# A change to a kernel

A Trainium2 kernel in raw Bass. Each change is traced through the code before it is run; then its result is given, and at the end why.

## The inputs

The reference program's inputs, by name, type and shape:

~~~text
x: float32 [2, 2048, 512]
cond_1024: float32 [2, 512]
L0_cond_weight: float32 [512, 512]
L0_attn_w_qkv: float32 [512, 1536]
L0_attn_w_out: float32 [512, 512]
L0_cond2_Wx: float32 [512, 512]
L0_cond2_Wh: float32 [512, 512]
L0_cond2_b: float32 [512]
L0_ffn_W1: float32 [512, 2048]
L0_ffn_b1: float32 [2048]
L0_ffn_W2: float32 [2048, 512]
L0_ffn_b2: float32 [512]
~~~

## The kernel

This version passes the check below. Parts that the changes do not touch are left out, as marked.

~~~python
from contextlib import ExitStack
import concourse.bass as bass
from concourse import mybir
P = 128
F32 = mybir.dt.float32
F32R = mybir.dt.float32r
I32 = mybir.dt.int32
I8 = mybir.dt.int8
ALU = mybir.AluOpType
ACT = mybir.ActivationFunctionType
AX_X = mybir.AxisListType.X
NEG_INF = -1e30
EPS = 1e-8
STATE_TOLERANCE = 2.0 ** -17
KB = 1024
SPLIT = ("xT", "x1T", "cT", "q", "k", "oT")
SBUF_FROM, SBUF_TO = 16512, 229344
class Item:
    def __init__(self, name):
        self.name, self.use, self.split = name, None, None
        self.kind, self.w = name.rstrip("_")[:-1], int(name.rstrip("_")[-1])
class Plan:
# ... lines 23 to 25 left out
        self.last = False
        use, split = use0, split0
        for s, row in enumerate(self.slots):
# ... lines 29 to 35 left out
def block_kernel(nc, x, cond, w_cond, w_qkv, w_out, w_x, w_h, b_h, w1, b1, w2, b2, out):
    B, L, D = x.shape
    DC = D // P
    HEAD = 32
    GH = P // HEAD
    WIN = P
    TT = 2 * WIN
    BLK = TT // WIN
    NT = B * L // TT
    TPB = NT // B
    RUN = 32
    COLS = B * L // RUN
    CPB = COLS // B
    CPT = TT // RUN
    MAX_SWEEPS = CPB + 1
    F = w1.shape[1]
    FC = F // P
    TS = 4
    NF = RUN // TS
    HR = 4
    assert COLS == P and D == 512 and WIN == P and TPB % 2 == 0
    SCALE = float(HEAD) ** -0.5
    COND_SCALE = float(D) ** -0.5
    UNITS = BLK * DC
    x_tiles = x.rearrange("b l d -> (b l) d").rearrange("(n q p) d -> n p q d", q=BLK, p=P)
    out_by_run = out.rearrange("b l d -> (b l) d").rearrange("(p t) d -> p t d", t=RUN)
    residual = nc.dram_tensor("residual", (B * L, D), F32, kind="Internal").ap()
    res_tiles = residual.rearrange("(n q p) d -> n p q d", q=BLK, p=P)
    res_by_run = residual.rearrange("(p t) d -> p t d", t=RUN)
    xp_dram = nc.dram_tensor("xp_dram", (NT, P, DC * TT), F32, kind="Internal").ap()
    h_dram = nc.dram_tensor("h_dram", (RUN, P, DC * COLS), F32, kind="Internal").ap()
    def put(name, shape, at, dt=F32):
        n = 4
        for d in shape[1:]:
            n *= d
        assert SBUF_FROM + at + n <= SBUF_TO, (name, at + n)
        return nc.alloc_sbuf_tensor_at(name, shape, dt, offset=SBUF_FROM + at), at + n
    def pair(name, shape, at):
        hi, at = put(name + "_hi", shape, at, F32R)
        lo, at = put(name + "_lo", shape, at, F32R)
        return (hi, lo), at
    R1, R2 = 0, 64 * KB
    w_cond_s, a = pair("w_cond", [P, DC, D], R1)
    w_qkv_s, a = pair("w_qkv", [P, DC, 3 * D], a)
    assert a == R2
    w_out_s, a = pair("w_out", [P, DC, D], R2)
    w_x_s, a = pair("w_x", [P, DC, D], a)
    x_nat = [None, None]
    x_nat[0], a = put("x_nat0", [P, BLK, D], a)
    x_nat[1], a = put("x_nat1", [P, BLK, D], a)
    x1_nat, a = put("x1_nat", [P, BLK, D], a)
    xT, a = pair("xT", [P, DC, TT], a)
    cT_at = a
    cT, a = pair("cT", [P, DC, TT], a)
    k_at = a
    kT, a = pair("kT", [P, DC, 4, P], a)
    v_nat, a = put("v_nat", [P, 4, D], a)
    q_one, a = pair("q_one", [P, GH, DC, TT], a)
    own_at = a
    own_T, prev_T, probs = [], [], []
    for group, name, n in ((own_T, "own_T", 2), (prev_T, "prev_T", 2), (probs, "probs", 4)):
        if group is probs:
            probs_at = a
        for i in range(n):
            t, a = put(f"{name}{i}", [P, GH, P], a)
            group.append(t)
    stage_k, stage_v, stage_own, stage_probs = (put(name, [P, DC, D], at)[0] for name, at in (
        ("stage_k", k_at), ("stage_v", k_at + 4 * DC * D), ("stage_own", own_at), ("stage_probs", probs_at)))
    oT, a = pair("oT", [P, DC, P], a)
    ident, a = put("ident", [P, P], a)
    own_mask, a = put("own_mask", [P, P], a)
    prev_mask, a = put("prev_mask", [P, P], a)
    xp_stage, a = put("xp_stage", [P, DC, TT], a)
    mix_end = a
    w_sq = (x1_nat, xp_stage)
# ... lines 111 to 167 left out
    with ExitStack() as ctx:
        def sem(name):
            return ctx.enter_context(nc.semaphore(name))
        ps = ctx.enter_context(nc.psum_tensor("ps", [P, 8, 512], F32))
# ... lines 172 to 175 left out
        w_in = [sem(f"w_in{i}") for i in range(6)]
# ... lines 177 to 181 left out
        setup_gps = sem("setup_gps")
# ... lines 183 to 189 left out
        split_hi = sem("split_hi")
# ... lines 191 to 226 left out
        relu_done = sem("relu_done")
        hid_hi = sem("hid_hi")
        hid_split = sem("hid_split")
        hid_used = sem("hid_used")
        y_full = sem("y_full")
        y_ready = sem("y_ready")
        res_back = sem("res_back")
        res_b2 = sem("res_b2")
        y_stored = [sem("y_stored0"), sem("y_stored1")]
        SET_IDENT, SET_Q, SET_ALL = 10, 12, 14
        parts = [(stage_probs, w_cond, w_cond_s, 0), (stage_k, w_qkv, w_qkv_s, D), (stage_own, w_qkv, w_qkv_s, 0),
                 (stage_v, w_qkv, w_qkv_s, 2 * D), (stage_probs, w_out, w_out_s, 0), (stage_own, w_x, w_x_s, 0)]
        parts = [(src[:, :, :], w.rearrange("(c p) n -> p c n", p=P)[:, :, at:at + D],
                  [t[:, :, at:at + D] for t in dst]) for src, w, dst, at in parts]
        STAGED_AFTER = {4: 1, 5: 3}
        WEIGHTS = len(parts)
        LAG_T, LAG_V = 4, 5
        CREDIT = 4
        SLOTS = UNITS + LAG_V
        FL = 2
        H_AT = 12
        MID = [["v1_", "x1T0", "x1T1"], [], ["xp0"], ["xp1"], ["xT0", "xT1"], ["cT0"], ["cT1"], ["k0"],
               ["oT0", "k1"], ["q0"], ["q1"], ["out0"], ["oT1", "v0", "out1"]]
        FIRST = [["xT0", "xT1"], ["cT0"], ["cT1"], [], ["k0"], ["k1"], [], [],
                 ["oT0", "q0"], ["q1"], [], ["out0"], ["oT1", "v0", "out1"]]
        ENDING = [["v1_", "x1T0", "x1T1"], [], ["xp0"], [], [], ["xp1"], [], [],
                  ["oT0"], ["out0"], [], [], ["oT1", "out1"], ["x1T0_", "x1T1_"], ["xp0_", "xp1_"]]
        BEFORE = [["xT0", "xT1"], ["cT0", "cT1"], ["k0", "k1"], ["q0", "q1"], ["v0", "v1"]]
        TURNS = ("xT", "x1T")
        before = Plan(BEFORE, 0, 0, 0, 0)
        first = Plan(FIRST, 0, 0, before.uses, before.splits)
        mid = Plan(MID, 0, 0, 0, 0)
        USE0 = before.uses + first.uses - mid.uses
        SPLIT0 = before.splits + first.splits - mid.splits
        assert mid.uses % 2 == 0 and len(MID) == len(FIRST) == SLOTS
        def plan_of(n, kind):
            if kind == "first":
                return first
            plan = Plan(ENDING if kind == "last" else MID, n * (mid.uses // 2), n * mid.splits, USE0, SPLIT0)
            plan.last = kind == "last"
            return plan
        def steps_before(n, half):
            return n * 2 * UNITS + half * (DC + 1)
        def emptied(eng, plan, name):
            use = plan.items[name].use
            eng.wait_ge(work_empty[use % 2], 1 + plan.rounds + use // 2 + 1)
        def last_emptied(eng, plan):
            use = plan.use0 - 1
            eng.wait_ge(work_empty[use % 2], 1 + plan.rounds + use // 2 + 1)
        def all_tiles(eng, tile):
            tile(0, 0, "first", 0)
            with eng.Fori(0, (NT - 2) // 2) as it:
                tile(it * 2 + 1, 1, "mid", it + 1)
                tile(it * 2 + 2, 0, "mid", it + 1)
            tile(NT - 1, 1, "last", NT // 2)
        def scores_of(par, u):
            all_s = score_bank[u % 2].rearrange("p b (h k) -> p (b h) k", h=2)
            first, second = all_s[:, :, 0:P], all_s[:, :, P:2 * P]
            return (all_s, second, first) if par == 0 and u < DC else (all_s, first, second)
        LAST = plan_of(NT - 1, "last")
        block = ctx.enter_context(nc.Block())
        @block.sync
        def _(sp):
# ... lines 290 to 292 left out
                sp.sem_inc(h_out[j], 16)
            for i in range(2):
                sp.sem_inc(y_stored[i], 16)
            sp.dma_start(x_nat[0][:, :, :], x_tiles[0]).then_inc(x_in[0], 16)
            for i in range(4):
                sp.dma_start(parts[i][0], parts[i][1]).then_inc(w_in[i], 16)
            sp.dma_start(x_nat[1][:, :, :], x_tiles[1]).then_inc(x_in[1], 16)
            for i in range(4, WEIGHTS):
                sp.wait_ge(w_lo, STAGED_AFTER[i])
                sp.dma_start(parts[i][0], parts[i][1]).then_inc(w_in[i], 16)
            def store_xp(plan, name, n):
                emptied(sp, plan, name)
                sp.dma_start(xp_dram[bass.ds(n, 1)].rearrange("n p f -> (n p) f"),
                             xp_stage[:, :, :].rearrange("p c t -> p (c t)")).then_inc(xp_out, 16)
            def tile(n, par, kind, load):
                plan = plan_of(n, kind)
                if kind == "mid":
                    store_xp(plan, "xp1", n - 1)
                emptied(sp, plan, "out1")
                sp.dma_start(res_tiles[bass.ds(n, 1)].rearrange("n p q d -> (n p) q d"), x1_nat[:, :, :])\
                    .then_inc(res_out, 16)
                if load:
                    sp.dma_start(x_nat[par][:, :, :], x_tiles[bass.ds(n + 2, 1)].rearrange("n p q d -> (n p) q d"))\
                        .then_inc(x_in[par], 16)
            tile(0, 0, "first", True)
            with sp.Fori(0, (NT - 4) // 2) as it:
                tile(it * 2 + 1, 1, "mid", True)
                tile(it * 2 + 2, 0, "mid", True)
            tile(NT - 3, 1, "mid", True)
            tile(NT - 2, 0, "mid", False)
            sp.wait_ge(work_full, LAST.first_use + LAST.items["v1_"].use + 1)
            def load_xp(n):
                sp.dma_start(xp[:, :, n * CPT:(n + 1) * CPT, :],
                             xp_dram[n].rearrange("p (c n t) -> p c n t", c=DC, t=RUN)).then_inc(xp_in, 16)
            sp.dma_start(w_h_sb[:, :, :], w_h.rearrange("(c p) n -> p c n", p=P)).then_inc(w_h_in, 16)
            sp.wait_ge(xp_out, 16 + 16 * (NT - 2))
            for n in range(NT - 2):
                load_xp(n)
            tile(NT - 1, 1, "last", False)
            sp.wait_ge(res_out, 16 + 16 * NT)
            def load_h(n, signal):
                sp.dma_start(h_in_sb[:, :, :, :].rearrange("p t c n -> p t (c n)"),
                             h_dram[bass.ds(n * TS, TS)].rearrange("t p f -> p t f")).then_inc(signal, 16)
# ... lines 336 to 339 left out
            with sp.While(lambda: sp.snap(again)):
                s = sp.snap(sweep, min_val=0, max_val=MAX_SWEEPS)
                def store_states(tr):
                    for j in range(HR):
                        t = tr * HR + j
                        sp.wait_ge(h_done, DC + (s * RUN + t + 1) * DC)
                        sp.dma_start(h_dram[bass.ds(t, 1)].rearrange("t p f -> (t p) f"),
                                     states[:, j, :, :].rearrange("p c n -> p (c n)")).then_inc(h_out[j], 16)
                EARLY = 5
# ... lines 349 to 360 left out
            sp.wait_ge(scan_over, 1)
            def ffn_tile(n, first, last):
                if first:
                    sp.wait_ge(w2_lo, FC)
                sp.wait_ge(y_ready, 1 + n * TS)
                sp.dma_start(res_in[:, :, :], res_by_run[:, bass.ds(n * TS, TS), :]).then_inc(res_back, 16)
                if not last:
                    sp.wait_ge(h_lo, n + 1)
                    load_h(n + 1, h_in)
                for q in range(TS):
                    sp.wait_ge(y_ready, 1 + n * TS + q + 1)
                    sp.dma_start(out_by_run[:, bass.ds(n * TS + q, 1), :].rearrange("p t d -> p (t d)"), y_out[q % 2][:, :])\
                        .then_inc(y_stored[q % 2], 16)
            ffn_tile(0, True, False)
            with sp.Fori(0, (NF - 2) // 2) as it:
                ffn_tile(it * 2 + 1, False, False)
                ffn_tile(it * 2 + 2, False, False)
            ffn_tile(NF - 1, False, True)
            for i in range(2):
                sp.wait_ge(y_stored[i], 16 + 16 * NF * TS // 2)
        @block.gpsimd
        def _(gp):
            nc.gpsimd.memset(ident[:, :], 0.0).then_inc(setup_gps, 1)
            nc.gpsimd.memset(own_mask[:, :], 1.0).then_inc(setup_gps, 1)
            nc.gpsimd.memset(prev_mask[:, :], 1.0).then_inc(setup_gps, 1)
            nc.gpsimd.memset(own_pred[:, :], 1).then_inc(setup_gps, 1)
            nc.gpsimd.memset(ones[:, :], 1.0).then_inc(setup_gps, 1)
            nc.gpsimd.memset(v_nat[:, 3, :], 0.0).then_inc(setup_gps, 1)
            gp.wait_ge(setup_gps, 6)
            nc.gpsimd.affine_select(out=ident[:, :], in_=ident[:, :], compare_op=ALU.not_equal, fill=1.0,
                                    base=0, pattern=[[-1, P]], channel_multiplier=1).then_inc(setup_gps, 1)
            nc.gpsimd.affine_select(out=own_mask[:, :], in_=own_mask[:, :], compare_op=ALU.is_ge, fill=0.0,
                                    base=0, pattern=[[1, P]], channel_multiplier=-1).then_inc(setup_gps, 1)
            nc.gpsimd.affine_select(out=prev_mask[:, :], in_=prev_mask[:, :], compare_op=ALU.is_ge, fill=0.0,
                                    base=-1, pattern=[[-1, P]], channel_multiplier=1).then_inc(setup_gps, 1)
            nc.gpsimd.affine_select(out=own_pred[:, :], in_=own_pred[:, :], compare_op=ALU.is_ge, fill=0,
                                    base=0, pattern=[[-1, P]], channel_multiplier=1).then_inc(setup_gps, 1)
            for t in q_one:
                nc.gpsimd.memset(t[:, :, :, :].bitcast(F32), 0.0).then_inc(setup_gps, 1)
            gp.wait_ge(w_lo, 4)
            for t in kT:
                nc.gpsimd.memset(t[:, :, 3, :].bitcast(F32), 0.0).then_inc(setup_gps, 1)
            def tile(n, par, kind, half):
                for u in range(UNITS):
                    gp.wait_ge(inv_ready, n * UNITS + u + 1)
                    nc.gpsimd.tensor_tensor(probs[u % 4][:, :, :], probs[u % 4][:, :, :],
                                            row_inv[:, u % 4, :].unsqueeze(2).to_broadcast([P, GH, P]),
                                            ALU.mult).then_inc(norm_done, 1)
            all_tiles(gp, tile)
# ... lines 410 to 417 left out
            for k in range(DC):
                gp.wait_ge(w1_in[k % 2], 16 * (k // 2 + 1))
                nc.gpsimd.tensor_copy(w1_s[0][:, k, :], w1_stage[k % 2][:, :]).then_inc(w1_hi, 1)
                gp.wait_ge(w1_hi, k + 1)
                nc.gpsimd.tensor_tensor(w1_s[1][:, k, :], w1_stage[k % 2][:, :], w1_s[0][:, k, :].bitcast(F32),
                                        ALU.subtract).then_inc(w1_lo, 1)
                if k + 2 < DC:
                    gp.wait_ge(w1_lo, k + 1)
                    gp.dma_start(w1_stage[k % 2][:, :], w1[(k + 2) * P:(k + 3) * P, :]).then_inc(w1_in[k % 2], 16)
            for m in range(FC):
                gp.wait_ge(w2_hi, m + 1)
                nc.gpsimd.tensor_tensor(w2_s[1][:, m, :], w2_stage[m][:, :], w2_s[0][:, m, :].bitcast(F32),
                                        ALU.subtract).then_inc(w2_lo, 1)
            gp.wait_ge(b2_in, 16)
            with gp.Fori(0, NF) as n:
                gp.wait_ge(res_back, (n + 1) * 16)
                nc.gpsimd.tensor_tensor(res_in[:, :, :], res_in[:, :, :],
                                        b2_rows[:, :].unsqueeze(1).to_broadcast([P, TS, D]), ALU.add).then_inc(res_b2, 1)
        @block.scalar
        def _(act):
            for b in range(B):
                act.dma_start(cond_T[:, :, b], cond[b].rearrange("(c p) -> p c", p=P),
                              allow_slow_non_contiguous=True).then_inc(cond_in, 16)
            act.dma_start(bh_T[:, :], b_h.rearrange("(c p) -> p c", p=P), allow_slow_non_contiguous=True).then_inc(biases_in, 16)
            act.dma_start(b1_T[:, :], b1.rearrange("(c p) -> p c", p=P), allow_slow_non_contiguous=True).then_inc(biases_in, 16)
            act.nop().then_inc(exp_done, CREDIT)
            act.nop().then_inc(h_done, DC)
            act.nop().then_inc(relu_done, 4)
            def w_part(i):
                act.wait_ge(w_in[i], 16)
                nc.scalar.activation(parts[i][2][0], parts[i][0], ACT.Copy).then_inc(w_hi, 1)
            w_part(0)
            act.wait_ge(setup_dve, 3)
            nc.scalar.activation(demod[:, :, :], ys[:, :, :], ACT.Sqrt).then_inc(setup_act, 1)
            def full(plan, item):
                act.wait_ge(work_full, plan.first_use + item.use + 1)
            def emit(plan, item, n, par):
                name, w = item.kind, item.w
                if name == "oT":
                    act.wait_ge(pv_done, CREDIT + n * UNITS + (w + 1) * DC)
                    nc.scalar.activation(oT[0][:, :, :], o_bank, ACT.Copy).then_inc(split_hi, 1)
                    return
                if name == "out":
                    return
                full(plan, item)
                bank = work_bank[item.use % 2]
                if name == "xT":
                    for j in range(2):
                        last = nc.scalar.activation(xT[0][:, 2 * w + j, :], bank[:, j * TT:(j + 1) * TT], ACT.Copy,
                                                    scale=ys_now[:, 2 * w + j:2 * w + j + 1])
                    last.then_inc(split_hi, 1)
                elif name == "cT":
                    for j in range(2):
                        last = nc.scalar.activation(cT[0][:, 2 * w + j, :], bank[:, j * TT:(j + 1) * TT], ACT.Copy,
                                                    scale=demod_now[:, 2 * w + j:2 * w + j + 1])
                    last.then_inc(split_hi, 1)
                elif name == "x1T":
                    nc.scalar.activation(xT[0][:, 2 * w:2 * w + 2, :], bank.rearrange("p (c t) -> p c t", c=2),
                                         ACT.Copy).then_inc(split_hi, 1)
                elif name == "q":
                    for r in range(GH):
                        rows = slice(r * HEAD, (r + 1) * HEAD)
                        last = nc.scalar.activation(q_one[0][rows, r, 2 * w:2 * w + 2, :],
                                                    bank[rows, :].rearrange("p (g t) -> p g t", g=2), ACT.Copy)
                    last.then_inc(split_hi, 1)
                elif name == "k":
                    nc.scalar.activation(kT[0][:, 2 * w:2 * w + 2, 2 * par:2 * par + 2, :],
                                         bank.rearrange("p (g s t) -> p g s t", g=2, s=2), ACT.Copy)\
                        .then_inc(split_hi, 1)
                elif name == "v":
                    nc.scalar.activation(v_nat[:, 2 * par + w, :], bank, ACT.Copy).then_inc(work_empty[item.use % 2], 1)
                elif name == "xp":
                    if w == 0 and not plan.last:
                        act.wait_ge(xp_out, 16 * n)
                    for j in range(2):
                        c = 2 * w + j
                        if plan.last:
                            k = NT - 1 if item.name[-1] == "_" else NT - 2
                            dst = xp[:, c, k * CPT:(k + 1) * CPT, :].rearrange("p n t -> p (n t)")
                        else:
                            dst = xp_stage[:, c, :]
                        last = nc.scalar.activation(dst, bank[:, j * TT:(j + 1) * TT], ACT.Identity,
                                                    bias=bh_T[:, c:c + 1])
                    last.then_inc(work_empty[item.use % 2], 1)
            act.wait_ge(now_set, 1)
            act.wait_ge(biases_in, 32)
            for i, row in enumerate(before.slots):
                if i == 2:
                    for part in (1, 2, 3):
                        w_part(part)
                    act.wait_ge(w_lo, 4)
                if i == 3:
                    act.wait_ge(setup_gps, SET_Q)
                for item in row:
                    emit(before, item, 0, 0)
            w_part(4)
            w_part(5)
            act.wait_ge(setup_gps, SET_ALL)
            def tile(n, par, kind, half):
                plan = plan_of(n, kind)
                for s in range(len(plan.slots)):
                    row = plan.slots[s]
                    if kind != "last" and s == plan.items["xT0"].slot:
                        act.wait_ge(now_set, n + 2)
                    if row and row[0].name[:2] == "oT":
                        emit(plan, row[0], n, par)
                        row = row[1:]
                    if s > 0 or kind == "first":
                        for item in row:
                            if item.kind in TURNS:
                                emit(plan, item, n, 1 - par)
                        row = [item for item in row if item.kind not in TURNS]
                    if s < UNITS:
                        U = n * UNITS + s
                        act.wait_ge(max_ready, U + 1)
                        act.wait_ge(turn_done, CREDIT + U + 1 - 4)
                        for r in range(GH):
                            last = nc.scalar.activation(
                                probs[s % 4][:, r, :], scores_of(par, s)[1][:, r, :], ACT.Exp,
                                bias=neg_max[:, s % 4, r:r + 1], scale=SCALE, accum_out=row_sum[:, s % 4, r:r + 1])
                        last.then_inc(exp_done, 1)
                    for item in row:
                        emit(plan, item, n, par if item.name == "v1_" else 1 - par)
            all_tiles(act, tile)
            act.wait_ge(flag_ready, 1)
# ... lines 543 to 545 left out
            with act.While(lambda: act.snap(again)):
                s = act.snap(sweep, min_val=0, max_val=MAX_SWEEPS)
                with act.Fori(0, RUN // HR) as tr:
                    for j in range(HR):
                        G = s * RUN + tr * HR + j
# ... lines 551 to 557 left out
            act.wait_ge(scan_over, 1)
            def h_part(n, par, first=False):
                if not first:
                    act.wait_ge(h_in, n * 16)
                nc.scalar.activation(h_s[par][0][:, :, :, :].rearrange("p t c n -> p (t c n)"),
                                     h_in_sb[:, :, :, :].rearrange("p t c n -> p (t c n)"), ACT.Copy).then_inc(h_hi, 1)
            def ffn_tile(n, par, first, last):
                for m in range(FC):
                    if first and m < FC // 2:
                        if m == 0:
                            act.wait_ge(w2_in, 16 * FC)
                        for c in (2 * m, 2 * m + 1):
                            nc.scalar.activation(w2_s[0][:, c, :], w2_stage[c][:, :], ACT.Copy).then_inc(w2_hi, 1)
                    act.wait_ge(hid_full, n * FC + m + 1)
                    act.wait_ge(hid_split, 2 + n * FC + m - 1)
# ... lines 573 to 585 left out
        def _(dve):
            step = [0]
            def then(ins):
                step[0] += 1
                ins.then_inc(setup_dve, 1)
                dve.wait_ge(setup_dve, step[0])
# ... lines 592 to 600 left out
            nc.vector.memset(before_tile[:, :], 0.0)
            dve.wait_ge(w_in[0], 16)
            for i, sq in enumerate(w_sq):
                half = stage_probs[:, 2 * i:2 * i + 2, :].rearrange("p a b -> p (a b)")
# ... lines 605 to 609 left out
            def w_rest(i):
                dve.wait_ge(w_hi, i + 1)
                nc.vector.tensor_tensor(parts[i][2][1], parts[i][0], parts[i][2][0].bitcast(F32),
                                        ALU.subtract).then_inc(w_lo, 1)
            w_rest(0)
            dve.wait_ge(setup_pe, 1)
# ... lines 616 to 626 left out
            def lo_part(plan, item, n, par):
                name, w = item.kind, item.w
                if name == "out":
                    dve.wait_ge(work_full, plan.first_use + item.use + 1)
                    if w == 0:
                        dve.wait_ge(res_out, 16 + n * 16)
                    nc.vector.tensor_tensor(x1_nat[:, w, :], work_bank[item.use % 2], x_nat[par][:, w, :], ALU.add)\
                        .then_inc(work_empty[item.use % 2], 1)
                    return
                if item.split is None:
                    return
                dve.wait_ge(split_hi, plan.first_split + item.split + 1)
                if name == "oT":
                    nc.vector.tensor_tensor(oT[1][:, :, :], o_bank, oT[0][:, :, :].bitcast(F32), ALU.subtract)\
                        .then_inc(o_ready, 1)
                    return
                bank = work_bank[item.use % 2]
                if name == "x1T":
                    last = nc.vector.tensor_tensor(xT[1][:, 2 * w:2 * w + 2, :], bank.rearrange("p (c t) -> p c t", c=2),
                                                   xT[0][:, 2 * w:2 * w + 2, :].bitcast(F32), ALU.subtract)
                elif name == "q":
                    for r in range(GH):
                        rows = slice(r * HEAD, (r + 1) * HEAD)
                        last = nc.vector.tensor_tensor(q_one[1][rows, r, 2 * w:2 * w + 2, :],
                                                       bank[rows, :].rearrange("p (g t) -> p g t", g=2),
                                                       q_one[0][rows, r, 2 * w:2 * w + 2, :].bitcast(F32), ALU.subtract)
                elif name == "k":
                    last = nc.vector.tensor_tensor(kT[1][:, 2 * w:2 * w + 2, 2 * par:2 * par + 2, :],
                                                   bank.rearrange("p (g s t) -> p g s t", g=2, s=2),
                                                   kT[0][:, 2 * w:2 * w + 2, 2 * par:2 * par + 2, :].bitcast(F32),
                                                   ALU.subtract)
                else:
                    dst, factor = (xT, ys_now) if name == "xT" else (cT, demod_now)
                    for j in range(2):
                        c = 2 * w + j
                        last = nc.vector.scalar_tensor_tensor(
                            out=dst[1][:, c, :], in0=bank[:, j * TT:(j + 1) * TT], scalar=factor[:, c:c + 1],
                            in1=dst[0][:, c, :].bitcast(F32), op0=ALU.mult, op1=ALU.subtract)
                last.then_inc(work_empty[item.use % 2], 1)
            for i, row in enumerate(before.slots):
                if i == 2:
                    for part in (1, 2, 3):
                        w_rest(part)
                if i == 3:
                    dve.wait_ge(setup_gps, SET_Q)
                for item in row:
                    lo_part(before, item, 0, 0)
            w_rest(4)
            w_rest(5)
            dve.wait_ge(setup_gps, SET_ALL)
            def tile(n, par, kind, half):
                plan = plan_of(n, kind)
                count = [0]
                def own(ins):
                    count[0] += 1
                    ins.then_inc(dve_step, 1)
                    dve.wait_ge(dve_step, steps_before(n, half) + count[0])
                if par == 0:
                    own(nc.vector.tensor_copy(before_now[:, :], before_tile[:, bass.ds(half, 1)]))
                def max_of(u):
                    dve.wait_ge(scores_done, n * UNITS + u + 1)
                    _, prev, own_s = scores_of(par, u)
                    if par == 0 and u < DC:
                        own(nc.vector.tensor_scalar(prev, prev, before_now[:, 0:1], None, ALU.add))
                    dve.sem_inc(select_gate, 1)
                    own(nc.vector.copy_predicated(prev, own_pred[:, :].unsqueeze(1).to_broadcast([P, GH, P]), own_s))
                    own(nc.vector.reduce_max(row_max[:, u % 4, :], prev, AX_X))
                    nc.vector.tensor_scalar(neg_max[:, u % 4, :], row_max[:, u % 4, :], -SCALE, None, ALU.mult)\
                        .then_inc(max_ready, 1)
                def invert(u):
                    dve.wait_ge(exp_done, CREDIT + n * UNITS + u + 1)
                    nc.vector.reciprocal(row_inv[:, u % 4, :], row_sum[:, u % 4, :]).then_inc(inv_ready, 1)
                def mask(u):
                    dve.wait_ge(turn_done, CREDIT + n * UNITS + u + 1)
                    dve.wait_ge(pv_done, CREDIT + n * UNITS + u - 1)
                    nc.vector.tensor_tensor(own_T[u % 2][:, :, :], turn_bank,
                                            own_mask[:, :].unsqueeze(1).to_broadcast([P, GH, P]), ALU.mult)
                    nc.vector.tensor_tensor(prev_T[u % 2][:, :, :], turn_bank,
                                            prev_mask[:, :].unsqueeze(1).to_broadcast([P, GH, P]), ALU.mult)\
                        .then_inc(masked, 1)
                for s in range(len(plan.slots)):
# ... lines 708 to 741 left out
            with dve.While(lambda: dve.snap(again)):
                s = dve.snap(sweep, min_val=0, max_val=MAX_SWEEPS)
                with dve.Fori(0, RUN // HR) as tr:
                    for j in range(HR):
                        G = s * RUN + tr * HR + j
# ... lines 747 to 752 left out
                STEPS = B + 4
                ends = states[:, HR - 1, :, :]
                dve.wait_ge(h_done, DC + (s + 1) * RUN * DC)
                for b in range(B):
                    lo = b * CPB
                    nc.vector.tensor_tensor(drift[:, :, lo:lo + CPB - 1], ends[:, :, lo:lo + CPB - 1],
                                            starts[:, :, lo + 1:lo + CPB], ALU.subtract).then_inc(state_step, 1)
                dve.wait_ge(state_step, s * STEPS + B)
                for b in range(B):
# ... lines 762 to 782 left out
            def h_rest(n, par):
                dve.wait_ge(h_hi, n + 1)
                nc.vector.tensor_tensor(h_s[par][1][:, :, :, :].rearrange("p t c n -> p (t c n)"),
                                        h_in_sb[:, :, :, :].rearrange("p t c n -> p (t c n)"),
                                        h_s[par][0][:, :, :, :].rearrange("p t c n -> p (t c n)").bitcast(F32),
                                        ALU.subtract).then_inc(h_lo, 1)
            def ffn_tile(n, par, last):
                for m in range(FC):
# ... lines 791 to 794 left out
                    nc.vector.tensor_tensor(hid_s[m % 4][1][:, :], hid_tmp[m % 2][:, :], hid_s[m % 4][0][:, :].bitcast(F32),
                                            ALU.subtract).then_inc(hid_split, 1)
                    if m == H_AT and not last:
                        h_rest(n + 1, 1 - par)
# ... lines 799 to 804 left out
            h_rest(0, 0)
            ffn_tile(0, 0, False)
            with dve.Fori(0, (NF - 2) // 2) as it:
                ffn_tile(it * 2 + 1, 1, False)
                ffn_tile(it * 2 + 2, 0, False)
            ffn_tile(NF - 1, 1, True)
        @block.tensor
        def _(pe):
            for j in range(2):
# ... lines 814 to 818 left out
            for m in range(DC):
                for k in range(DC):
                    sq = w_sq[k // 2][:, :, :].rearrange("p a b -> p (a b)")
                    at = (k % 2) * D + m * P
                    last = nc.tensor.matmul(ps[:, 0, m * B:(m + 1) * B], sq[:, at:at + P],
                                            ys_sq[:, k, :], start=(k == 0), stop=(k == DC - 1))
            last.then_inc(setup_pe, 1)
            pe.wait_ge(setup_dve, 3)
            pe.wait_ge(setup_gps, SET_IDENT)
            def three(dst, a, b, first, last):
                nc.tensor.matmul(dst, a[0], b[0], start=first, stop=False)
                nc.tensor.matmul(dst, a[0], b[1], start=False, stop=False)
                return nc.tensor.matmul(dst, a[1], b[0], start=False, stop=last)
            def turn(bank, src, w):
                for j in range(2):
                    for q in range(BLK):
                        c = 2 * w + j
                        last = nc.tensor.transpose(bank[:, j * TT + q * P:j * TT + (q + 1) * P],
                                                   src[:, q, c * P:(c + 1) * P], ident[:, :])
                return last
            def product(bank, weight, col, src, w):
                for j in range(2):
                    c = col + (2 * w + j) * P
                    for k in range(DC):
                        last = three(bank[:, j * TT:(j + 1) * TT], [p[:, k, c:c + P] for p in weight],
                                     [p[:, k, :] for p in src], k == 0, k == DC - 1)
                return last
            def rows(bank, src, q, weight, col):
                for k in range(DC):
                    last = three(bank, [p[:, k, q * P:(q + 1) * P] for p in src],
                                 [p[:, k, col:col + D] for p in weight], k == 0, k == DC - 1)
                return last
            def emit(plan, item, par, half):
                name, w, bank = item.kind, item.w, work_bank[item.use % 2]
                pe.wait_ge(work_empty[item.use % 2], 1 + plan.rounds + item.use // 2)
                if name == "xT":
                    if w == 0:
                        pe.wait_ge(x_in[par], 16 * (half + 1))
                    last = turn(bank, x_nat[par], w)
                elif name == "cT":
                    if w == 0:
                        emptied(pe, plan, "xT1")
                    last = product(bank, w_cond_s, 0, xT, w)
                elif name == "q":
                    last = product(bank, w_qkv_s, 0, cT, w)
                elif name == "k":
                    if w == 0:
                        emptied(pe, plan, "cT1")
                    last = product(bank, w_qkv_s, D, cT, w)
                elif name == "v":
                    last = rows(bank, cT, w, w_qkv_s, 2 * D)
                elif name == "out":
                    last = rows(bank, oT, 0, w_out_s, 0)
                elif name == "x1T":
                    if w == 0 and item.name == "x1T0_":
                        emptied(pe, plan, "out1")
                    elif w == 0:
                        last_emptied(pe, plan)
                    last = turn(bank, x1_nat, w)
                elif name == "xp":
                    if w == 0:
                        emptied(pe, plan, item.name.replace("xp0", "x1T1"))
                    last = product(bank, w_x_s, 0, xT, w)
                last.then_inc(work_full, 1)
            for row in before.slots:
# ... lines 884 to 889 left out
            def tile(n, par, kind, half):
                plan = plan_of(n, kind)
                def scores(u):
                    q, g = divmod(u, DC)
                    slot = 2 * par + q
                    if u == 0 and kind == "first":
                        pe.wait_ge(setup_gps, SET_ALL)
                    pe.wait_ge(exp_done, CREDIT + n * UNITS + u - 1)
                    both = slice(0, 4, 3) if slot == 0 else slice(slot - 1, slot + 1)
                    for r in range(GH):
                        last = three(scores_of(par, u)[0][:, r, :].rearrange("p (s k) -> p s k", s=2),
                                     [t[:, r, g, q * P:(q + 1) * P] for t in q_one], [t[:, g, both, :] for t in kT],
                                     True, True)
                    last.then_inc(scores_done, 1)
                def turn_probs(u):
                    pe.wait_ge(norm_done, n * UNITS + u + 1)
                    pe.wait_ge(masked, 1 + n * UNITS + u)
                    for r in range(GH):
                        last = nc.tensor.transpose(turn_bank[:, r, :], probs[u % 4][:, r, :], ident[:, :])
                    last.then_inc(turn_done, 1)
                def probs_v(u):
                    q, g = divmod(u, DC)
                    slot = 2 * par + q
                    if u == 0 and kind == "first":
                        last_emptied(pe, plan)
                    elif u == 0:
                        emptied(pe, plan, "v1_")
                    pe.wait_ge(masked, 1 + n * UNITS + u + 1)
                    if g == 0:
                        pe.wait_ge(o_ready, 1 + n * BLK + q)
                    for probs_T, s, first in ((prev_T, (slot - 1) % 4, True), (own_T, slot, False)):
                        for r in range(GH):
                            cols = slice(g * P + r * HEAD, g * P + (r + 1) * HEAD)
                            last = nc.tensor.matmul(o_bank[r * HEAD:(r + 1) * HEAD, g, :], v_nat[:, s, cols],
                                                    probs_T[u % 2][:, r, :], start=first, stop=not first,
                                                    tile_position=(0, r * HEAD))
                    last.then_inc(pv_done, 1)
                for s, row in enumerate(plan.slots):
                    if s < UNITS:
                        scores(s)
                    for item in row:
                        if item.kind in TURNS or item.name == "v1_":
# ... lines 932 to 936 left out
                    for item in row:
                        if item.kind == "oT" or item.kind in TURNS or item.name == "v1_":
                            continue
                        if item.kind == "out":
                            pe.wait_ge(o_ready, 1 + n * BLK + item.w + 1)
                            if kind == "first":
                                pe.wait_ge(w_lo, WEIGHTS)
                        emit(plan, item, 1 - par, half)
# ... lines 945 to 952 left out
            with pe.While(lambda: pe.snap(again)):
                s = pe.snap(sweep, min_val=0, max_val=MAX_SWEEPS)
                with pe.Fori(0, RUN // HR) as tr:
                    for j in range(HR):
                        G = s * RUN + tr * HR + j
# ... lines 958 to 966 left out
                pe.wait_ge(off_ready, s + 1)
                nc.tensor.matmul(ps[0:1, 0, 0:1], off[:, :], ones[:, :], start=True, stop=True).then_inc(count_ready, 1)
                pe.wait_ge(flag_ready, s + 2)
                pe.reg_add(sweep, sweep, 1)
                pe.reg_load(again, sweep_on[0:1, 0:1])
            pe.wait_ge(w1_lo, DC)
            def ffn_tile(n, par, first):
                for i in range(FC + FL):
                    if i < FC:
# ... lines 976 to 1005 left out
_INS = ["x", "cond_1024", "L0_cond_weight", "L0_attn_w_qkv", "L0_attn_w_out", "L0_cond2_Wx", "L0_cond2_Wh",
        "L0_cond2_b", "L0_ffn_W1", "L0_ffn_b1", "L0_ffn_W2", "L0_ffn_b2"]
def kernel(**inputs):
# ... lines 1009 to 1014 left out
    for name in _INS:
        a = _np.ascontiguousarray(inputs[name])
        arrays[f"in_{name}_dram"] = a
        args.append(nc.dram_tensor(f"in_{name}_dram", a.shape, _mybir.dt.from_np(a.dtype), kind="ExternalInput").ap())
    out = nc.dram_tensor("out_dram", inputs["x"].shape, _mybir.dt.float32, kind="ExternalOutput").ap()
# ... lines 1020 to 1023 left out
~~~

## The check

Each version is built for the chip and then run in the instruction-level simulator with its race detector on. The run must end, and the outputs must be finite and agree with the reference within bounds. A version can fail by a data race, a semaphore race, a deadlock, NaN or inf, wrong values, a read of memory that it has not written, or a refusal by the build. The simulator fills memory that was never written with NaN and refuses most reads of bytes that still belong to an earlier tile.

## Change 1, to the kernel above

~~~diff
--- before.py
+++ after.py
@@ -90,7 +90,7 @@
     k_at = a
     kT, a = pair("kT", [P, DC, 4, P], a)
     v_nat, a = put("v_nat", [P, 4, D], a)
-    q_one, a = pair("q_one", [P, GH, DC, TT], a)
+    qT, a = pair("qT", [P, DC, TT], a)
     own_at = a
     own_T, prev_T, probs = [], [], []
     for group, name, n in ((own_T, "own_T", 2), (prev_T, "prev_T", 2), (probs, "probs", 4)):
@@ -233,7 +233,7 @@
         res_back = sem("res_back")
         res_b2 = sem("res_b2")
         y_stored = [sem("y_stored0"), sem("y_stored1")]
-        SET_IDENT, SET_Q, SET_ALL = 10, 12, 14
+        SET_IDENT, SET_ALL = 10, 12
         parts = [(stage_probs, w_cond, w_cond_s, 0), (stage_k, w_qkv, w_qkv_s, D), (stage_own, w_qkv, w_qkv_s, 0),
                  (stage_v, w_qkv, w_qkv_s, 2 * D), (stage_probs, w_out, w_out_s, 0), (stage_own, w_x, w_x_s, 0)]
         parts = [(src[:, :, :], w.rearrange("(c p) n -> p c n", p=P)[:, :, at:at + D],
@@ -395,8 +395,6 @@
                                     base=-1, pattern=[[-1, P]], channel_multiplier=1).then_inc(setup_gps, 1)
             nc.gpsimd.affine_select(out=own_pred[:, :], in_=own_pred[:, :], compare_op=ALU.is_ge, fill=0,
                                     base=0, pattern=[[-1, P]], channel_multiplier=1).then_inc(setup_gps, 1)
-            for t in q_one:
-                nc.gpsimd.memset(t[:, :, :, :].bitcast(F32), 0.0).then_inc(setup_gps, 1)
             gp.wait_ge(w_lo, 4)
             for t in kT:
                 nc.gpsimd.memset(t[:, :, 3, :].bitcast(F32), 0.0).then_inc(setup_gps, 1)
@@ -475,11 +473,8 @@
                     nc.scalar.activation(xT[0][:, 2 * w:2 * w + 2, :], bank.rearrange("p (c t) -> p c t", c=2),
                                          ACT.Copy).then_inc(split_hi, 1)
                 elif name == "q":
-                    for r in range(GH):
-                        rows = slice(r * HEAD, (r + 1) * HEAD)
-                        last = nc.scalar.activation(q_one[0][rows, r, 2 * w:2 * w + 2, :],
-                                                    bank[rows, :].rearrange("p (g t) -> p g t", g=2), ACT.Copy)
-                    last.then_inc(split_hi, 1)
+                    nc.scalar.activation(qT[0][:, 2 * w:2 * w + 2, :], bank.rearrange("p (c t) -> p c t", c=2),
+                                         ACT.Copy).then_inc(split_hi, 1)
                 elif name == "k":
                     nc.scalar.activation(kT[0][:, 2 * w:2 * w + 2, 2 * par:2 * par + 2, :],
                                          bank.rearrange("p (g s t) -> p g s t", g=2, s=2), ACT.Copy)\
@@ -506,8 +501,6 @@
                     for part in (1, 2, 3):
                         w_part(part)
                     act.wait_ge(w_lo, 4)
-                if i == 3:
-                    act.wait_ge(setup_gps, SET_Q)
                 for item in row:
                     emit(before, item, 0, 0)
             w_part(4)
@@ -645,11 +638,8 @@
                     last = nc.vector.tensor_tensor(xT[1][:, 2 * w:2 * w + 2, :], bank.rearrange("p (c t) -> p c t", c=2),
                                                    xT[0][:, 2 * w:2 * w + 2, :].bitcast(F32), ALU.subtract)
                 elif name == "q":
-                    for r in range(GH):
-                        rows = slice(r * HEAD, (r + 1) * HEAD)
-                        last = nc.vector.tensor_tensor(q_one[1][rows, r, 2 * w:2 * w + 2, :],
-                                                       bank[rows, :].rearrange("p (g t) -> p g t", g=2),
-                                                       q_one[0][rows, r, 2 * w:2 * w + 2, :].bitcast(F32), ALU.subtract)
+                    last = nc.vector.tensor_tensor(qT[1][:, 2 * w:2 * w + 2, :], bank.rearrange("p (c t) -> p c t", c=2),
+                                                   qT[0][:, 2 * w:2 * w + 2, :].bitcast(F32), ALU.subtract)
                 elif name == "k":
                     last = nc.vector.tensor_tensor(kT[1][:, 2 * w:2 * w + 2, 2 * par:2 * par + 2, :],
                                                    bank.rearrange("p (g s t) -> p g s t", g=2, s=2),
@@ -667,8 +657,6 @@
                 if i == 2:
                     for part in (1, 2, 3):
                         w_rest(part)
-                if i == 3:
-                    dve.wait_ge(setup_gps, SET_Q)
                 for item in row:
                     lo_part(before, item, 0, 0)
             w_rest(4)
@@ -825,10 +813,10 @@
             last.then_inc(setup_pe, 1)
             pe.wait_ge(setup_dve, 3)
             pe.wait_ge(setup_gps, SET_IDENT)
-            def three(dst, a, b, first, last):
-                nc.tensor.matmul(dst, a[0], b[0], start=first, stop=False)
-                nc.tensor.matmul(dst, a[0], b[1], start=False, stop=False)
-                return nc.tensor.matmul(dst, a[1], b[0], start=False, stop=last)
+            def three(dst, a, b, first, last, at=(0, 0)):
+                nc.tensor.matmul(dst, a[0], b[0], start=first, stop=False, tile_position=at)
+                nc.tensor.matmul(dst, a[0], b[1], start=False, stop=False, tile_position=at)
+                return nc.tensor.matmul(dst, a[1], b[0], start=False, stop=last, tile_position=at)
             def turn(bank, src, w):
                 for j in range(2):
                     for q in range(BLK):
@@ -897,9 +885,10 @@
                     pe.wait_ge(exp_done, CREDIT + n * UNITS + u - 1)
                     both = slice(0, 4, 3) if slot == 0 else slice(slot - 1, slot + 1)
                     for r in range(GH):
+                        rows = slice(r * HEAD, (r + 1) * HEAD)
                         last = three(scores_of(par, u)[0][:, r, :].rearrange("p (s k) -> p s k", s=2),
-                                     [t[:, r, g, q * P:(q + 1) * P] for t in q_one], [t[:, g, both, :] for t in kT],
-                                     True, True)
+                                     [t[rows, g, q * P:(q + 1) * P] for t in qT], [t[rows, g, both, :] for t in kT],
+                                     True, True, (r * HEAD, 0))
                     last.then_inc(scores_done, 1)
                 def turn_probs(u):
                     pe.wait_ge(norm_done, n * UNITS + u + 1)
~~~

### Trace

1. The hunks, in order.
- `q_one` pair `[P, GH, DC, TT]` becomes `qT` pair `[P, DC, TT]`; the tensors chained after it, up to `mix_end`, move.
- `SET_Q` goes; `SET_ALL` drops from 14 to 12.
- The two `q_one` memsets on GpSimd go, each one increment of `setup_gps`.
- ScalarE "q": one full-partition Copy into `qT[0]`, one `split_hi` increment.
- `act.wait_ge(setup_gps, SET_Q)` goes.
- VectorE "q": one subtract into `qT[1]`, then `work_empty`.
- `dve.wait_ge(setup_gps, SET_Q)` goes.
- `three` gains `tile_position=at`, default `(0, 0)`.
- `scores`: both operands are sliced to `rows` of 32 partitions, position `(r * HEAD, 0)`, output unchanged in `score_bank[u % 2]`.

2. Layout. D = 512, so DC = 4, GH = 4, TT = 256. One `q_one` tensor takes 4·4·4·256 = 16384 bytes per partition, the pair 32 KiB. One `qT` tensor takes 4096 bytes, the pair 8 KiB. The tensors chained after the pair move down by 24 KiB, so space only shrinks up to `mix_end`.
Does a stage buffer now overlap `qT`? `kT` pair: 2·4·4·4·128 = 16384 bytes, so `stage_k` and `stage_v` (8192 each) cover exactly the `kT` pair. `v_nat` follows with 8192 bytes, then `qT`. `stage_own` starts at `own_at`, after `qT`, and covers `own_T` and `prev_T` (4 × 2048). `stage_probs` covers the four `probs`. All are relative to recorded offsets, so none lands on `qT`. Lines 111 to 167, which place the later-phase tensors, are left out.

3. The count on `setup_gps`. Six memsets give 6, four `affine_select` give 10 = `SET_IDENT`. Previously two `q_one` memsets gave 12 and two `kT` memsets 14. Now the `kT` memsets, behind `gp.wait_ge(w_lo, 4)`, give 11 and 12 = `SET_ALL`. The waits on `SET_ALL` by ScalarE, VectorE and TensorE equal the final total. The wait for 10 can be met only by the first ten increments if `w_lo` cannot reach 4 early: parts 1 to 3 are split at `i == 2`, after the xT and cT rows, which need TensorE past `pe.wait_ge(setup_gps, SET_IDENT)`. So 11 and 12 come after that wait has passed. No cycle arises either, since GpSimd's first ten increments wait on nothing outside GpSimd.

4. The removed `SET_Q` waits. They stood before row 3, `["q0", "q1"]`, ordering the q writes after the zeroing memsets. No GpSimd instruction writes `qT` now. They also implied the masks were set, which `SET_ALL` still covers before the first tile on both engines.

5. Who writes `qT` before its first read? In `BEFORE`, q0 (w = 0) writes `qT[.][:, 0:2, :]` and q1 writes `[:, 2:4, :]`, all 128 partitions, all 256 columns. The whole pair is written, with no zero fill needed. ScalarE reads the bank after `full(plan, item)`, and VectorE after `split_hi`, so the two engines are not in the bank together. Increments per item stay one `split_hi` and one `work_empty`. Shapes: bank `[128, 512]` viewed as `[128, 2, 256]` against `[128, 2, 256]`. VectorE has one PSUM and one SBUF input, which is legal.

6. Overwrite of `qT` while scores still read it? UNITS = 8, so scores run in slots 0 to 7. In `MID` q0 and q1 sit in slots 9 and 10, in `FIRST` in slots 8 and 9. Their matmuls are issued after scores(7), and ScalarE writes only after `work_full` from those matmuls. The Trainium skill, TensorE page, states that matmuls start and complete in program order, so the read is over by then. The waits ahead of the next tile's scores(0) lie partly in lines left out; the diff does not touch them.

7. The arithmetic. Before, `q_one[:, r, g, ...]` held head r on partitions 32r to 32r+31 and zeros elsewhere, so a contraction over 128 rows picked head r out of `kT`. Now the contraction is over those 32 rows directly. For r = 2, g = 1, q = 0: stationary `qT[64:96, 1, 0:128]` (K = 32, M = 128), moving `kT[64:96, 1, both, :]` (2 × 128 columns), output `[128, 2, 128]`. The sum is the same. The TensorE page asks that the row of the tile position match the operands' start partition and the column match the output's: rows 0, 32, 64, 96 match `r * HEAD`, and the output starts at partition 0. The other printed callers, `product` and `rows`, get `(0, 0)` with operands and output from partition 0. The local `rows` in `scores` shadows the helper only inside `scores`, which does not call it.

8. Where do the four heads write in PSUM? `all_s = score_bank[u % 2].rearrange("p b (h k) -> p (b h) k", h=2)`. The definition of `score_bank` is left out, but the printed use fixes the form: index `(b h)` runs over r = 0 to 3 with h = 2, so b has size 2, and `all_s[:, :, P:2 * P]` gives k = 256 fp32 columns, 1 KiB. With `ps` of `[P, 8, 512]`, each b is one 2 KiB bank.
- r = 0: bank b0, columns 0–255, row tile 0.
- r = 1: bank b0, columns 256–511, row tile 32.
- r = 2: bank b1, columns 0–255, row tile 64.
- r = 3: bank b1, columns 256–511, row tile 96.
All write partitions 0 to 127, so all four quadrants.

9. Written-bits. The `start=True` matmul of r = 1 clears the bits of the whole bank b0 after the three matmuls of r = 0 have been issued, and r = 0 adds nothing later. In program order the sums survive.

10. Are the writes of r = 0 and r = 1 kept apart? Earlier, all twelve matmuls used the full array. Now the third matmul of r = 0, `matmul(dst, a[1], b[0], ..., tile_position=(0, 0))`, is followed at once by the first of r = 1 at `(32, 0)`. The loop `for r in range(GH)` holds no wait, and the only increment is `last.then_inc(scores_done, 1)` after r = 3. The TensorE page states that matmuls in distinct row groups run concurrently, starting a few nanoseconds apart; order of start and end does not exclude overlap. The Trainium skill, PSUM page, states that different row tiles may not access one bank at the same time, that software must synchronise them, and that such writes into one bank and quadrant raise the collision error at four or more columns. Here each writes 256 columns into the same bank and quadrants; disjoint columns do not help. The same pair recurs for r = 2 and r = 3 in b1. `probs_v` uses `(0, r * HEAD)`, column tiles on different quadrants, which is the allowed case.

11. Weighing. Semaphore counts, layout, initialisation of `qT` and the arithmetic hold. The one fault is two row tiles writing one PSUM bank with nothing between them, present on every schedule from scores(0) of tile 0, at the step from r = 0 to r = 1. A refusal of the tiled float32r operands by the build would come earlier, but no printed line shows a broken rule. The run is expected to fail on a PSUM bank conflict.

Verdict before the run: it fails with a data race (chance of passing: 25 in 100).

### Result

The version failed with a data race.

~~~text
PsumBankConflict: PSUM bank conflict (core 0): PE WRITE(ps) and the earlier PE WRITE(ps) both use PSUM bank 2, partitions 0-31, and nothing orders them: the earlier instruction is PE instruction #195 and engine PE is only synchronized with PE instructions through #168. PSUM collision: two Tensor Engine matmuls from different row tiles (stationary operands at SBUF partitions 0 and 32, tiling mode 32x128) write the same PSUM bank quadrant (partitions 0-127 and 0-127) without ordering. The PE array runs different row tiles of one tiling mode concurrently; on trn2 this is NRT error 1004 (PSUM_COLLISION) at 4 or more fp32 columns per matmul and silently wrong sums at 1-2 columns.
Prior Instruction I-3603 :  PE Matmult out=[dt.float32@ps_set+1024:[[4096, 128], [1, 256]]] in=[dt.float32r@kT_hi_64_set:[[2048, 32], [384, 2], [1, 128]], dt.float32r@qT_lo_68_set:[[1024, 32], [1, 128]]] start_tensor_calc=False stop_tensor_calc=True tile_size=(32, 128) tile_position=(0, 0) 
Current Instruction I-3604 :  PE Matmult out=[dt.float32@ps_set+1280:[[4096, 128], [1, 256]]] in=[dt.float32r@kT_hi_64_set+65536:[[2048, 32], [384, 2], [1, 128]], dt.float32r@qT_hi_67_set+32768:[[1024, 32], [1, 128]]] start_tensor_calc=True stop_tensor_calc=False tile_size=(32, 128) tile_position=(32, 0) 
~~~

## Trying a fix

Step 10 found it: I-3603 is the last matmul of r = 0, I-3604 the first of r = 1, both in bank 2 at row tiles 0 and 32. The repair pairs heads across banks and makes TensorE wait on a completion before a bank's second head.

~~~diff
--- before.py
+++ after.py
@@ -231,4 +231,5 @@
         y_full = sem("y_full")
         y_ready = sem("y_ready")
+        pair_done = sem("pair_done")
         res_back = sem("res_back")
         res_b2 = sem("res_b2")
@@ -885,9 +886,13 @@
                     pe.wait_ge(exp_done, CREDIT + n * UNITS + u - 1)
                     both = slice(0, 4, 3) if slot == 0 else slice(slot - 1, slot + 1)
-                    for r in range(GH):
+                    for r in (0, 2, 1, 3):
+                        if r == 1:
+                            pe.wait_ge(pair_done, n * UNITS + u + 1)
                         rows = slice(r * HEAD, (r + 1) * HEAD)
                         last = three(scores_of(par, u)[0][:, r, :].rearrange("p (s k) -> p s k", s=2),
                                      [t[rows, g, q * P:(q + 1) * P] for t in qT], [t[rows, g, both, :] for t in kT],
                                      True, True, (r * HEAD, 0))
+                        if r == 2:
+                            last.then_inc(pair_done, 1)
                     last.then_inc(scores_done, 1)
                 def turn_probs(u):
~~~

Heads 0 and 2 use separate banks, as do 1 and 3. Matmuls complete in program order, so the increment on head 2 covers head 0, and the wait for n * UNITS + u + 1 matches one increment per unit. Reuse two units later is held by exp_done. The wait follows its own increment, so no cycle arises. The remaining risk is a fault hidden in the later phases, where left-out lines place tensors near the moved ones. Chance of passing: 80 in 100.

The patched version passed the check.

The run confirms that the wait on `pair_done` orders the row tiles sharing a bank, r = 0 before 1 and r = 2 before 3, and that the new layout passes; the patched version was not run on a chip. It cures the fault. It gives up overlap between the pairs, and head 1 also waits for head 2, which uses another bank. The forecast's remark on later phases guessed at left-out lines.

## Why change 1 failed

The Trainium skill, PSUM page, decides the case: TensorE writes from different row tiles into one bank and quadrant need ordering by software. Before the change, the zero-padded `q_one` let every matmul of `scores` contract over all 128 rows of the array, so two heads could share a bank without being two row tiles.

A chip would be harmed: the page reports error 1004 at four or more columns. This kernel on a chip: not run.

The trace in hindsight. Step 10 decided it, naming the exact pair reported. Step 8 inferred the form of `score_bank` from its use, the definition being left out; the message's two output offsets confirm it for r = 0 and r = 1. Steps 2 and 6 leaned on left-out lines for later-phase placement and for the waits before the next tile's scores; no printed line settles these, but the patched version, which keeps the new layout and whose `scores` still reads `qT`, passed the check. Step 11's doubt about a build refusal is settled, since the run reached these matmuls. The r = 2, r = 3 pair was not reported, as the run stopped first; in the patched version the same wait orders it.

To carry over. When a change turns full-array matmuls into row tiles, list the PSUM bank and quadrants each row tile writes. Different row tiles of one tiling mode may share a bank and quadrant only with a wait or an explicit drain between them, even on disjoint columns.
